# A change to a kernel

A Trainium2 kernel in raw Bass. Each change is traced through the code before it is run; then its result is given, and at the end why.

## The inputs

From the reference program:

~~~python
kernel_name = 'mk_decoder_postln_d1_seqx_r4_3c1b0a'
~~~

The reference program's inputs, by name, type and shape:

~~~text
x: float32 [16, 256, 256]
ctx_1024: float32 [16, 256, 256]
L0_attn_Wq: float32 [256, 256]
L0_attn_bq: float32 [256]
L0_attn_Wk: float32 [256, 256]
L0_attn_bk: float32 [256]
L0_attn_Wv: float32 [256, 256]
L0_attn_bv: float32 [256]
L0_attn_Wo: float32 [256, 256]
L0_attn_bo: float32 [256]
L0_xattn_in_proj_w: float32 [768, 256]
L0_xattn_in_proj_b: float32 [768]
L0_xattn_out_proj_w: float32 [256, 256]
L0_xattn_out_proj_b: float32 [256]
L0_ffn_router_weight: float32 [32, 256]
L0_ffn_router_bias: float32 [32]
L0_ffn_gate_w: float32 [32, 128, 256]
L0_ffn_up_w: float32 [32, 128, 256]
L0_ffn_down_w: float32 [32, 256, 128]
L0_ffn_shared_gate_w: float32 [256, 256]
L0_ffn_shared_up_w: float32 [256, 256]
L0_ffn_shared_down_w: float32 [256, 256]
~~~

## The kernel

This version passes the check below. Parts that the changes do not touch are left out, as marked.

~~~python
import numpy as np
import concourse.bass as bass
from concourse import mybir
from contextlib import ExitStack
P = 128
D = 256
DK = D // P
S = 256
T = S // P
H, HD = 16, 16
CH = 64
NP = H // 2
E, EI = 32, 128
GRP, GE = 4, E // 4
TOPK, TOPG = 4, 2
SH = 256
ROUTE_SCALE = 2.5
LN_EPS = 1e-5
BIG = 1e30
RW = D + 2
UNROLL = 8
ROWS = 16
# ... lines 23 to 29 stand in the diff
    "a_tanh", "a_v", "a_vo", "a_x1", "a_x1T", "a_x2", "a_x2T", "a_xbT", "a_yb", "a_z", "g_frs", "g_iota", "g_own",
    "g_pow1", "g_pow2", "g_row", "g_rs1", "g_rs2", "g_sum", "g_xc", "g_xc2", "ld_base", "ld_cT", "ld_const",
# ... lines 32 to 51 stand in the diff
        np.ones((P, P)),
        (p[:, None] // HD % 2 == np.arange(2)[None]),
        np.concatenate([((np.arange(62)[None] - 30) % 16 // 2 == 0) & (np.arange(62)[None] >= 30) &
                        (p[:, None] // CH == (a + np.arange(62)[None]) % 2) for a in range(2)], axis=1),
        np.concatenate([p[:, None] == 32 * q + np.arange(D)[None] // HD for q in range(4)], axis=1),
        np.tile(np.arange(E) * region + P + 1.0, (P, 1)),
        (p[:, None] <= np.arange(E)[None]),
        np.tile(np.arange(table), (P, 1)),
        p[:, None],
        n * TOPK + np.arange(blocks)[None, :] * P + p[:, None],
    ]
    at, out = 0, {}
    for name, a in zip(("ident", "before", "ones", "headmask", "denmask", "spread", "region", "upto", "blockno", "part", "nowhere"), parts):
        out[name] = (at, a.shape[1])
        at += a.shape[1]
    return out, np.concatenate([a.astype(np.float32) for a in parts], axis=1)
def build(nc, d, out):
    F32, I32 = mybir.dt.float32, mybir.dt.int32
    ALU, ACT, AX = mybir.AluOpType, mybir.ActivationFunctionType, mybir.AxisListType
# ... lines 71 to 77 stand in the diff
    base = nc.dram_tensor("base", (N, D), F32).ap()
    ctx = ExitStack()
    with ctx:
        def sb(name, shape, dt=F32):
            return ctx.enter_context(nc.sbuf_tensor(f"{name}_tile", shape, dt))
        def sem(name):
            return ctx.enter_context(nc.semaphore(name))
        bank = [ctx.enter_context(nc.psum_tensor(f"bank{b}", [P, 512], F32)) for b in range(8)]
        const = sb("const", [P, sum(w for _, w in CC.values())])
        def c(name, rows=P):
            at, w = CC[name]
            return const[0:rows, at:at + w]
# ... lines 90 to 98 left out
        w_flat = w_expert[:, :, :].rearrange("p e n -> p (e n)")
        w_attn = w_flat[:, E * 3 * D - DK * 4 * D:].rearrange("p (k j n) -> p k j n", k=DK, j=4)
        bo_rows = w_flat[0:1, DK * 3 * P:DK * 3 * P + 2 * D].rearrange("p (j n) -> p j n", j=2)
        rep = w_flat[:, 0:DK * 3 * P].rearrange("p (k j n) -> p k j n", k=DK, j=3)
# ... lines 103 to 108 left out
        counts = sb("counts", [E, 1])
        cnt_i = sb("cnt_i", [E, 1], I32)
        nblk = sb("nblk", [E, 1])
# ... lines 112 to 115 left out
        dest_id = sb("dest_id", [P, TOPK, T], I32)
# ... lines 117 to 164 left out
        row = sa("row", [P, TOPK, T, RW])
# ... lines 166 to 179 left out
        wraw = sa("wraw", [P, T, E])
        mine = sa("mine", [P, T, TOPK, E])
        key = sa("key", [P, T, E])
        slot = sa("slot", [P, T, 8])
        idx = sa("idx", [P, T, TOPK], I32)
        ctx_a.close()
# ... lines 186 to 192 stand in the diff
        idcol = [sb(f"idcol{u}", [P, 1], I32) for u in range(ROWS)]
        xbT = [sb(f"xbT{u}", [P, D]) for u in range(2)]
        gb = [sb(f"gb{u}", [P, EI]) for u in range(2)]
        hb1 = [sb(f"hb1_{u}", [P, EI]) for u in range(2)]
        hb = [sb(f"hb{u}", [P, EI]) for u in range(2)]
        hbT = [sb(f"hbT{u}", [P, EI]) for u in range(2)]
        yb = [sb(f"yb{u}", [P, D]) for u in range(YS)]
        base_sb = sb("base_sb", [P, TILES, D])
        f4 = [w_flat[:, u * TOPK * FT * D:(u + 1) * TOPK * FT * D].rearrange("p (k t d) -> p k t d", k=TOPK, t=FT)
# ... lines 202 to 207 left out
        SEM = {name: sem(name) for name in SEMAPHORES}
# ... lines 209 to 211 left out
        class Own:
            def __init__(self, e, name):
                self.e, self.name, self.n = e, name, 0
            def __call__(self, ins):
                self.n += 1
                ins.then_inc(SEM[self.name], 1)
# ... lines 218 to 229 stand in the diff
        def transpose(e, o, i):
            return e.transpose(o, i, ident)
        def pe_setup(e):
            e.wait_ge(SEM["ld_qk"], 16 * 2)
            for db in range(DK):
                for k in range(DK):
# ... lines 236 to 243 left out
            e.wait_ge(SEM["v_rep"], 1)
# ... lines 245 to 252 left out
        def pe_setup_out(e):
            e.wait_ge(SEM["ld_const"], 16 * 5)
            for j, (w, wi) in enumerate(((w_attn, 3), (w_cross, 3))):
# ... lines 256 to 258 left out
                m = e.matmul(bank[6][:, j * D:(j + 1) * D], c("ones", 1), bo_rows[:, j, :], start=False, stop=True)
            m.then_inc(SEM["p_setup"], 1)
        def pe_z(e, i):
            e.wait_ge(SEM["ld_xT"], 16 * (i + 1))
            after(e, SEM["a_pTb"], i - 1)
            after(e, SEM["v_key"], i - 3)
            after(e, SEM["v_mx"], i)
# ... lines 266 to 270 left out
        def pe_vo(e, i):
# ... lines 272 to 275 left out
            after(e, SEM["v_o"], i - 1)
# ... lines 277 to 297 left out
        def pe_av1(e, i):
            e.wait_ge(SEM["a_prT"], i + 1)
            e.wait_ge(SEM["a_vo"], i + 1)
            after(e, SEM["v_shb"], i)
# ... lines 302 to 306 left out
        def pe_x1T(e, i):
            e.wait_ge(SEM["a_x1"], i + 1)
            after(e, SEM["v_ve1"], min(i + 1, nseq))
# ... lines 310 to 313 left out
        def pe_k(e, i):
            e.wait_ge(SEM["ld_cT"], 16 * (i + 1))
            after(e, SEM["v_shb"], i)
# ... lines 317 to 341 left out
        def pe_scores2(e, i):
# ... lines 343 to 347 left out
            after(e, SEM["v_hs"], i - 2)
            for t in range(T):
                for hf in range(DK):
                    for a in range(2):
                        for j in range(4):
                            ch, rows = 2 * t + a, slice(32 * j, 32 * j + 32)
                            at = (t * DK + hf) * 2 * CH
                            m = e.matmul(bank[2 + j][a * CH:(a + 1) * CH, at:at + 2 * CH],
                                         qT[rows, hf, ch * CH:(ch + 1) * CH],
                                         kM[rows, hf, ch, :, :], start=True, stop=True)
            m.then_inc(SEM["p_s2"], 1)
        def pe_pTa(e, i):
            e.wait_ge(SEM["a_sha"], i + 1)
            after(e, SEM["v_shb"], min(i + 1, nseq))
# ... lines 362 to 366 left out
        def pe_pTb(e, i):
            e.wait_ge(SEM["a_shb"], i + 1)
            after(e, SEM["a_vo"], min(i + 2, nseq))
            after(e, SEM["v_acc"], i - 2)
            after(e, SEM["v_key"], i - 2)
            after(e, SEM["v_mx"], min(i + 2, nseq))
# ... lines 373 to 392 left out
        def pe_av2(e, i):
# ... lines 394 to 399 left out
            for t in range(T):
                for g in range(DK):
                    for a in range(2):
                        at = slice(g * S + t * P + a * CH, g * S + t * P + (a + 1) * CH)
                        for j in range(4):
                            m = e.matmul(bank[0][32 * j:32 * j + 32, at], vM[:, t, 4 * g + j, a * 2 * HD:(a + 1) * 2 * HD],
                                         own[t][:, 4 * g + j, a * CH:(a + 1) * CH], start=True, stop=True)
            m.then_inc(SEM["p_av2"], 1)
        def pe_spread(e, i):
            e.wait_ge(SEM["v_rden"], i + 1)
            after(e, SEM["v_rden"], min(i + 1, nseq))
            for t in range(T):
                for a in range(2):
                    for g in range(DK):
                        at = slice(g * S + t * P + a * CH, g * S + t * P + (a + 1) * CH)
                        for j in range(4):
                            dims = (2 * t + a) * D + g * P + 32 * j
                            m = e.matmul(bank[7][32 * j:32 * j + 32, at], c("spread")[:, dims:dims + 32], rden[i % 2][:, :],
                                         start=True, stop=True)
            m.then_inc(SEM["p_spread"], 1)
        def pe_out2(e, i):
            e.wait_ge(SEM["v_o"], i + 1)
            after(e, SEM["v_h1"], i - 1)
            after(e, SEM["v_ve2"], i)
# ... lines 424 to 428 left out
        def pe_x2T(e, i):
            e.wait_ge(SEM["a_x2"], i + 1)
            after(e, SEM["a_sc"], i)
            after(e, SEM["v_o"], min(i + 2, nseq))
# ... lines 433 to 446 left out
        def pe_gate(e, i):
            e.wait_ge(SEM["a_x2T"], i + 1)
            e.wait_ge(SEM["ld_w"], 16 * 3)
            after(e, SEM["v_h1"], i)
            after(e, SEM["v_ve2"], min(i + 2, nseq))
# ... lines 452 to 456 left out
        def pe_up(e, i):
# ... lines 458 to 460 left out
            after(e, SEM["v_hs"], i)
# ... lines 462 to 466 left out
        def pe_shared_out(e, i):
            e.wait_ge(SEM["v_hs"], i + 1)
# ... lines 469 to 471 left out
            after(e, SEM["v_acc"], i)
# ... lines 473 to 477 left out
        def pe_rank(e, i):
            e.wait_ge(SEM["v_msel"], i + 1)
            after(e, SEM["a_pTb"], min(i + 3, nseq))
            after(e, SEM["v_key"], i)
            f = lambda a: a[:, :, :].rearrange("p t x -> p (t x)")
            e.matmul(bank[1][:, 0:T * E], c("before"), f(msel), start=True, stop=False)
            m = e.matmul(bank[1][:, 0:T * E], c("ones"), f(macc), start=False, stop=True)
            m.then_inc(SEM["p_rank"], 1)
        def pe_tables(e):
            e.wait_ge(SEM["v_key"], nseq)
            e.wait_ge(SEM["v_acc"], nseq)
            e.matmul(bank[7][0:E, 0:1], macc[:, 0, :], c("ones")[:, 0:1], start=True, stop=True)\
                .then_inc(SEM["p_tab"], 1)
            e.wait_ge(SEM["v_nblk"], 1)
            e.matmul(bank[7][0:E, 1:2], c("upto", E), nblk[:, :], start=True, stop=True).then_inc(SEM["p_tab"], 1)
            e.wait_ge(SEM["v_onehot"], 1)
            e.matmul(bank[5][0:1, 0:TABLE], counts[:, :], onehot[:, :], start=True, stop=True)
# ... lines 495 to 501 stand in the diff
            n = number(b, u)
            e.wait_ge(SEM[f"ld_row{n % ROWS}"], 16 * (n // ROWS + 1))
            after(e, SEM["a_xbT"], n - 1)
            for k in range(DK):
                m = transpose(e, bank[u % 2][:, k * P:(k + 1) * P], rowsb[n % ROWS][:, k * P:(k + 1) * P])
            m.then_inc(SEM["p_xbT"], 1)
        def pe_gu(e, b, u, w):
            n = number(b, u)
            e.wait_ge(SEM["a_xbT"], n + 1)
# ... lines 511 to 517 stand in the diff
            e.wait_ge(SEM["v_hb"], n + 1)
            transpose(e, bank[4 + u % 2][:, 0:P], hb[u % 2][:, :]).then_inc(SEM["p_hbT"], 1)
        def pe_down(e, b, u, w):
# ... lines 521 to 534 stand in the diff
                e.dma_start(f4[u][:, :, :, :],
                            y[0:TOPK * N, :].rearrange("(k p j) d -> p k j d", k=TOPK, p=P)
                            [:, :, g * FT:(g + 1) * FT, :]).then_inc(SEM[f"ld_f{u}"], 16)
        def vec_out(e, ch):
            def sums(g):
                u, n = g % STEPS, g // STEPS + 1
                e.wait_ge(SEM[f"ld_f{u}"], 16 * n)
                ch(e.tensor_tensor(flat(f4[u][:, 0, :, :]), flat(f4[u][:, 0, :, :]), flat(f4[u][:, 1, :, :]), ALU.add))
                e.wait_ge(SEM["g_sum"], g + 1)
                e.tensor_tensor(flat(f4[u][:, 0, :, :]), flat(f4[u][:, 0, :, :]), flat(f4[u][:, 2, :, :]), ALU.add)\
                    .then_inc(SEM["v_sum"], 1)
                e.wait_ge(SEM["v_sum"], g + 1)
# ... lines 547 to 552 left out
                e.tensor_scalar(fve[u][:, :], fag[u][:, :, 1], LN_EPS, None, ALU.add).then_inc(SEM["v_fve"], 1)
            def means(g):
                u, n = g % STEPS, g // STEPS + 1
                e.wait_ge(SEM["g_frs"], g + 1)
                e.scalar_tensor_tensor(fnmr[u][:, :], fag[u][:, :, 0], -1.0, frs[u][:, :], ALU.mult, ALU.mult)\
                    .then_inc(SEM["v_nmr"], 1)
# ... lines 559 to 563 left out
        def pool_out(e):
            def sums(g):
# ... lines 566 to 569 left out
                e.tensor_tensor(flat(f4[u][:, 2, :, :]), flat(f4[u][:, 2, :, :]), flat(f4[u][:, 3, :, :]), ALU.add)\
                    .then_inc(SEM["g_own"], 1)
                e.wait_ge(SEM["g_own"], g + 1)
                e.tensor_tensor(flat(f4[u][:, 2, :, :]), flat(f4[u][:, 2, :, :]),
                                flat(base_sb[:, g * FT:(g + 1) * FT, :]), ALU.add).then_inc(SEM["g_sum"], 1)
            def power(g):
                u, n = g % STEPS, g // STEPS + 1
                e.wait_ge(SEM["v_fve"], g + 1)
# ... lines 578 to 583 left out
        def act_out(e):
            for g in range(GROUPS):
                u, n = g % STEPS, g // STEPS + 1
                e.wait_ge(SEM["v_nmr"], g + 1)
# ... lines 588 to 597 left out
        def _(e):
            pe_setup(e)
            e.wait_ge(SEM["v_setup"], 1)
            for t in range(nseq + 5):
# ... lines 602 to 607 left out
                if live(t):
                    if t == 0:
                        e.wait_ge(SEM["v_setup"], 2)
# ... lines 611 to 629 left out
                if live(t):
                    if t == 0:
                        e.wait_ge(SEM["v_setup"], 3)
# ... lines 633 to 644 left out
                    pe_x1T(e, t)
                if live(t - 1):
                    pe_spread(e, t - 1)
                if live(t):
                    pe_q(e, t)
                if live(t - 1):
# ... lines 651 to 677 stand in the diff
            e.wait_ge(SEM["p_z"], i + 1)
            after(e, SEM["p_s1"], i)
            for k in range(DK):
                m = e.activation(zT[:, k, :], bank[1][:, k * S:(k + 1) * S], ACT.Identity, bias=g_bias[:, k, 0:1])
            m.then_inc(SEM["a_z"], 1)
        def act_k(e, i):
            e.wait_ge(SEM["p_k"], i + 1)
            e.wait_ge(SEM["v_bk"], 1)
            after(e, SEM["p_s2"], i)
            for k in range(DK):
                for hh in range(2):
                    places = slice(0, 4, 3) if hh == 0 else slice(1, 3)
# ... lines 690 to 694 left out
        def act_v(e, i):
            e.wait_ge(SEM["p_v"], i + 1)
            after(e, SEM["p_av2"], i)
            for t in range(T):
                for hh in range(2):
                    for a in range(2):
                        rows = slice((a ^ hh) * CH, ((a ^ hh) + 1) * CH)
                        at = (2 * a + hh) * HD
                        m = e.activation(vM[rows, t, :, at:at + HD],
                                         bank[2][rows, t * D + hh * P:t * D + (hh + 1) * P].rearrange("p (n d) -> p n d", d=HD),
                                         ACT.Copy)
            m.then_inc(SEM["a_v"], 1)
        def act_vo(e, i):
            e.wait_ge(SEM["p_vo"], i + 1)
            e.wait_ge(SEM["v_r"], i + 1)
# ... lines 710 to 713 left out
        def act_tanh(e, i):
            e.wait_ge(SEM["p_s1"], i + 1)
            e.wait_ge(SEM["v_r"], i + 1)
            after(e, SEM["a_pr"], i)
            after(e, SEM["v_mx"], i)
# ... lines 719 to 722 left out
        def act_pr(e, i):
            e.wait_ge(SEM["v_mx"], i + 1)
            after(e, SEM["p_prT"], i)
            after(e, SEM["v_ve1"], i)
# ... lines 727 to 750 left out
        def act_sha(e, i):
            e.wait_ge(SEM["v_sha"], i + 1)
            f = sha[:, :, :].rearrange("p j x -> p (j x)")
            e.activation(f, f, ACT.Exp, scale=HD ** -0.5).then_inc(SEM["a_sha"], 1)
        def act_shb(e, i):
            e.wait_ge(SEM["v_shb"], i + 1)
# ... lines 757 to 770 left out
        def act_num(e, i):
            e.wait_ge(SEM["p_av2"], i + 1)
            after(e, SEM["p_out2"], i)
            after(e, SEM["v_o"], i)
# ... lines 775 to 783 left out
        def act_norm2(e, i):
# ... lines 785 to 787 left out
            after(e, SEM["v_acc"], i - 1)
# ... lines 789 to 792 left out
        def act_sc(e, i):
            e.wait_ge(SEM["p_router"], i + 1)
            after(e, SEM["v_msel"], i)
            after(e, SEM["v_route"], i)
            e.activation(sc[:, :, :].rearrange("p a b -> p (a b)"), bank[7][:, 0:T * E], ACT.Tanh, scale=0.5)\
                .then_inc(SEM["a_sc"], 1)
        def act_gates(e, i):
            e.wait_ge(SEM["p_sg"], i + 1)
            after(e, SEM["p_shout"], i)
            after(e, SEM["v_h1"], i)
            after(e, SEM["v_hs"], i)
            e.activation(hs[:, :, :].rearrange("p a b -> p (a b)"), bank[6][:, :], ACT.Tanh, scale=0.5)\
                .then_inc(SEM["a_hg"], 1)
        def act_xbT(e, b, u):
            n = number(b, u)
            e.wait_ge(SEM["p_xbT"], n + 1)
            after(e, SEM["p_gu"], n - 1)
            copy(e, xbT[u % 2][:, :], bank[u % 2][:, 0:D], "a_xbT")
        def act_gb(e, b, u):
            n = number(b, u)
            e.wait_ge(SEM["p_gu"], n + 1)
            after(e, SEM["v_hb"], n - 1)
            e.activation(gb[u % 2][:, :], bank[2 + u % 2][:, 0:EI], ACT.Tanh, scale=0.5).then_inc(SEM["a_gb"], 1)
        def act_yb(e, b, u):
            n = number(b, u)
            e.wait_ge(SEM["p_down"], n + 1)
            after(e, SEM[f"st_y{n % YS}"], 16 * (n // YS))
            e.activation(yb[n % YS][:, :], bank[6 + u % 2][:, 0:D], ACT.Copy, scale=rowsb[n % ROWS][:, D:D + 1])\
                .then_inc(SEM["a_yb"], 1)
        @blk.scalar
        def _(e):
            e.wait_ge(SEM["v_setup"], 1)
# ... lines 825 to 862 left out
                    act_norm2(e, t - 2)
            e.wait_ge(SEM["v_tab"], 1)
            act_xbT(e, 0, 0)
            act_xbT(e, 0, 1)
            act_gb(e, 0, 0)
            act_xbT(e, 0, 2)
# ... lines 869 to 883 stand in the diff
            after(e, SEM["a_tanh"], i)
            after(e, SEM["a_vo"], i)
            after(e, SEM["v_mx"], i)
            for t in range(T):
                m = e.tensor_scalar(r_sb[:, t:t + 1], bank[(0, 7)[t]][:, D:D + 1],
                                    c_bqbk[:, 0:1], None, ALU.add)
            ch(m)
            e.tensor_scalar(r_half[:, :], r_sb[:, :], 0.5, None, ALU.mult)
            e.tensor_scalar(r_neg[:, :], r_sb[:, :], -1.0, None, ALU.mult).then_inc(SEM["v_r"], 1)
        def vec_th(e, i, ch):
            e.wait_ge(SEM["a_tanh"], i + 1)
            t1, t2 = t12[:, 0, :, :], t12[:, 1, :, :]
            for t in range(T):
                m = e.scalar_tensor_tensor(t1[:, t, :], bank[1][:, t * S:(t + 1) * S], r_neg[:, t:t + 1], t1[:, t, :],
                                           ALU.max, ALU.add)
            ch(m)
            f = lambda a: a.rearrange("p a b -> p (a b)")
            ch(e.scalar_tensor_tensor(f(t1), f(t2), 1.5, f(t1), ALU.mult, ALU.add))
            ch(e.tensor_reduce(mx[:, :], t1, AX.X, ALU.max))
            e.tensor_scalar(nmx[:, :], mx[:, :], -0.1, None, ALU.mult).then_inc(SEM["v_mx"], 1)
        def stats(e, ch, stats, aggr, neg, ve, told, src):
# ... lines 905 to 910 left out
            e.tensor_scalar(neg[:, :], aggr[:, :, 0], -1.0, None, ALU.mult)
            e.tensor_scalar(ve[:, :], aggr[:, :, 1], LN_EPS, None, ALU.add).then_inc(SEM[told], 1)
        def vec_x1(e, i, ch):
# ... lines 914 to 919 left out
            for t in range(T):
                m = e.scalar_tensor_tensor(xc[:, t, :], bank[5][:, t * D:(t + 1) * D], den[:, t:t + 1],
                                           xc[:, t, :], ALU.mult, ALU.add)
            ch(m)
            stats(e, ch, st1, ag1, neg1, ve1, "v_ve1", xc)
        def vec_mxa(e, i, ch):
# ... lines 926 to 929 left out
            m.then_inc(SEM["v_mxa"], 1)
        def vec_sha(e, i, ch):
            e.wait_ge(SEM["v_mxa"], i + 1)
# ... lines 933 to 936 left out
            for j in range(4):
                most = mxa[:, j, :].rearrange("p (c o) -> p c o", o=1).to_broadcast([P, 4, CH])
                m = e.tensor_tensor(sha[:, j, :].rearrange("p (b c) -> p b c", c=CH),
                                    bank[2 + j][:, 0:0 + 4 * CH].rearrange("p (a b) -> p a b", b=CH),
                                    most, ALU.subtract)
            m.then_inc(SEM["v_sha"], 1)
        def vec_mxb(e, i, ch):
# ... lines 944 to 947 left out
            m.then_inc(SEM["v_mxb"], 1)
        def vec_shb(e, i, ch):
            e.wait_ge(SEM["v_mxb"], i + 1)
# ... lines 951 to 954 left out
            for j in range(4):
                most = mxb[i % 2][:, j, :].rearrange("p (c o) -> p c o", o=1).to_broadcast([P, 4, CH])
                m = e.tensor_tensor(shb[:, j, :].rearrange("p (b c) -> p b c", c=CH),
                                    bank[2 + j][:, 256:256 + 4 * CH].rearrange("p (a b) -> p a b", b=CH),
                                    most, ALU.subtract)
            m.then_inc(SEM["v_shb"], 1)
        def vec_rden(e, i, ch):
            e.wait_ge(SEM["p_den"], i + 1)
            after(e, SEM["p_spread"], i - 1)
            e.reciprocal(rden[i % 2][:, :], bank[7][:, 0:CH]).then_inc(SEM["v_rden"], 1)
        def vec_o(e, i, ch):
# ... lines 966 to 968 left out
            e.tensor_tensor(f, bank[7][:, :], f, ALU.mult).then_inc(SEM["v_o"], 1)
        def vec_x2(e, i, ch):
# ... lines 971 to 973 left out
            ch(e.tensor_tensor(f, bank[6][:, :], f, ALU.add))
            after(e, SEM["a_x2"], i - 1)
            after(e, SEM["g_rs2"], i - 1)
            stats(e, ch, st2, ag2, neg2[i % 2], ve2[i % 2], "v_ve2", xc2[i % 2])
        def vec_route(e, i, ch):
            e.wait_ge(SEM["a_sc"], i + 1)
            after(e, SEM["v_msel"], i)
            ch(e.tensor_scalar(sc[:, :, :], sc[:, :, :], 0.5, 0.5, ALU.mult, ALU.add))
            rb = bias_router[:, :].rearrange("p (a b) -> p a b", a=1).to_broadcast([P, T, E])
            ch(e.tensor_tensor(sfc[:, :, :], sc[:, :, :], rb, ALU.add))
# ... lines 984 to 987 left out
            ch(e.tensor_tensor(gs[:, :, 0:GRP], g8[:, :, :, 0], g8[:, :, :, 1], ALU.add))
# ... lines 989 to 996 left out
            for t in range(T):
                m = e.tensor_tensor(tmp[:, t, 0:E].rearrange("p (a b) -> p a b", a=GRP),
                                    sfc[:, t, :].rearrange("p (a b) -> p a b", a=GRP),
                                    gsel[:, t, :].rearrange("p (a b) -> p a b", b=1).to_broadcast([P, GRP, GE]),
                                    ALU.mult)
            ch(m)
            ch(e.tensor_scalar(tmp[:, :, 0:E], tmp[:, :, 0:E], 0.0, None, ALU.add))
# ... lines 1004 to 1006 left out
            ch(e.tensor_copy(ev[:, :, 0:TOPK], em[:, :, 0:TOPK]))
            for t in range(T):
                m = e.match_replace(er[:, t, :], ev[:, t, :], tmp[:, t, :], BIG)
            m.then_inc(SEM["v_route"], 1)
        def vec_choice(e, i, ch):
            e.wait_ge(SEM["v_route"], i + 1)
            after(e, SEM["p_rank"], i)
            after(e, SEM["v_key"], i)
            ch(e.tensor_scalar(msel[:, :, :], er[:, :, 0:E], BIG, None, ALU.is_ge))
            for t in range(1, T):
                ch(e.tensor_tensor(macc[:, t, :], macc[:, t - 1, :], msel[:, t - 1, :], ALU.add))
            ch(e.tensor_tensor(wraw[:, :, :], sc[:, :, :], msel[:, :, :], ALU.mult))
            ch(e.tensor_reduce(wsum[:, :], wraw[:, :, :], AX.X, ALU.add))
            ch(e.tensor_scalar(wsum[:, :], wsum[:, :], 1e-20, None, ALU.add))
            ch(e.reciprocal(wsum[:, :], wsum[:, :]))
            for t in range(T):
                m = e.tensor_scalar(wraw[:, t, :], wraw[:, t, :], wsum[:, t:t + 1], 0.5 * ROUTE_SCALE,
                                    ALU.mult, ALU.mult)
            m.then_inc(SEM["v_msel"], 1)
        def vec_hs1(e, i, ch):
            e.wait_ge(SEM["a_hg"], i + 1)
            f = hs[:, :, :].rearrange("p a b -> p (a b)")
            e.scalar_tensor_tensor(f, f, 1.0, bank[6][:, :], ALU.add, ALU.mult).then_inc(SEM["v_h1"], 1)
        def vec_hs2(e, i, ch):
            e.wait_ge(SEM["p_su"], i + 1)
            e.wait_ge(SEM["v_h1"], i + 1)
            f = hs[:, :, :].rearrange("p a b -> p (a b)")
            e.tensor_tensor(f, f, bank[3][:, :], ALU.mult).then_inc(SEM["v_hs"], 1)
        def vec_key(e, i, ch):
# ... lines 1036 to 1038 left out
            ch(e.tensor_tensor(key[:, :, :], rank, start, ALU.add))
            ch(e.tensor_tensor(macc[:, 0, :], macc[:, T - 1, :], msel[:, T - 1, :], ALU.add))
            ch(e.tensor_tensor(key[:, :, :], key[:, :, :], msel[:, :, :], ALU.mult))
# ... lines 1042 to 1044 left out
            ch(e.tensor_tensor(mine[:, :, :, :],
                               key[:, :, :].rearrange("p t (k x) -> p t k x", k=1).to_broadcast([P, T, TOPK, E]),
                               slot[:, :, 0:TOPK].rearrange("p t (k x) -> p t k x", x=1).to_broadcast([P, T, TOPK, E]),
                               ALU.is_equal))
            ch(e.tensor_tensor(mine[:, :, :, :], mine[:, :, :, :],
                               wraw[:, :, :].rearrange("p t (k x) -> p t k x", k=1).to_broadcast([P, T, TOPK, E]),
                               ALU.mult))
            after(e, SEM["st_rowa"], 16 * TOPK * i)
            after(e, SEM["st_rowb"], 16 * TOPK * i)
            e.wait_ge(SEM["g_row"], i + 1)
            e.tensor_scalar(idx[:, :, :], slot[:, :, 0:TOPK], -1.0, None, ALU.add).then_inc(SEM["v_idx1"], 1)
            e.tensor_scalar(row[:, :, :, D + 1].bitcast(I32), row[:, :, :, D + 1].bitcast(I32), float(T), None, ALU.add)
            e.tensor_reduce(row[:, :, :, D].rearrange("p k t -> p t k"), mine[:, :, :, :], AX.X, ALU.add)\
                .then_inc(SEM["v_key"], 1)
        def vec_acc(e, i, ch):
            e.wait_ge(SEM["p_shout"], i + 1)
            e.wait_ge(SEM["a_x2"], i + 1)
            after(e, SEM["st_base"], 16 * i)
            for t in range(T):
                m = e.scalar_tensor_tensor(acc_sb[:, t, :], bank[0][:, t * D:(t + 1) * D], 0.5, x2[i % 2][:, t, :],
                                           ALU.mult, ALU.add)
            m.then_inc(SEM["v_acc"], 1)
        def vec_tables(e, ch):
            e.wait_ge(SEM["p_tab"], 1)
            ch(e.tensor_copy(counts[:, :], bank[7][0:E, 0:1]))
            ch(e.tensor_scalar(cnt_i[:, :], counts[:, :], float(P - 1), None, ALU.add))
            ch(e.tensor_scalar(cnt_i[:, :], cnt_i[:, :], 7, None, ALU.logical_shift_right))
            e.tensor_copy(nblk[:, :], cnt_i[:, :]).then_inc(SEM["v_nblk"], 1)
            e.wait_ge(SEM["p_tab"], 2)
            ch(e.tensor_copy(upto[:, :], bank[7][0:E, 1:2]))
            e.tensor_tensor(start[:, :], upto[:, :], nblk[:, :], ALU.subtract)
            ch(e.tensor_scalar(past[:, :], c("blockno", E), upto[:, 0:1], None, ALU.is_ge))
            e.scalar_tensor_tensor(onehot[:, :], c("blockno", E), start[:, 0:1], past[:, :], ALU.is_ge, ALU.subtract)\
                .then_inc(SEM["v_onehot"], 1)
            e.wait_ge(SEM["p_tab"], 3)
            ch(e.tensor_tensor(tab[:, 0, :], c("blockno", 1), bank[6][0:1, TABLE:2 * TABLE], ALU.subtract))
            e.tensor_scalar(tab[:, 1, :], bank[6][0:1, 0:TABLE], float(E - 1), None, ALU.min)
            ch(e.tensor_scalar(tab[:, 2, :], bank[5][0:1, 0:TABLE], float(-P), None, ALU.add))
# ... lines 1083 to 1100 stand in the diff
        def vec_hb(e, b, u):
            n = number(b, u)
            e.wait_ge(SEM["a_gb"], n + 1)
            e.scalar_tensor_tensor(hb1[u % 2][:, :], gb[u % 2][:, :], 1.0, bank[2 + u % 2][:, 0:EI],
                                   ALU.add, ALU.mult).then_inc(SEM["v_hb1"], 1)
            e.wait_ge(SEM["v_hb1"], n + 1)
            after(e, SEM["p_hbT"], n - 1)
            e.tensor_tensor(hb[u % 2][:, :], hb1[u % 2][:, :], bank[2 + u % 2][:, EI:2 * EI], ALU.mult)\
                .then_inc(SEM["v_hb"], 1)
        def vec_idx(e, n):
            e.wait_ge(SEM[f"ld_row{n % ROWS}"], 16 * (n // ROWS + 1))
            after(e, SEM[f"st_y{n % YS}"], 16 * ((n - ROWS) // YS + 1))
            e.tensor_tensor(idcol[n % ROWS][:, :], rowsb[n % ROWS][:, D + 1:RW].bitcast(I32), away[:, n:n + 1],
                            ALU.max).then_inc(SEM["v_idx"], 1)
        def vec_hbT(e, b, u):
            n = number(b, u)
            e.wait_ge(SEM["p_hbT"], n + 1)
            after(e, SEM["p_down"], n - 1)
            e.tensor_copy(hbT[u % 2][:, :], bank[4 + u % 2][:, 0:EI]).then_inc(SEM["v_hbT"], 1)
        @blk.vector
        def _(e):
            ch = Own(e, "v_own")
            e.memset(half_neg[:, :], -0.5).then_inc(SEM["v_const"], 1)
            e.memset(zrow[:, :], 0.0).then_inc(SEM["v_zrow"], 1)
            e.wait_ge(SEM["v_zrow"], 1)
            e.wait_ge(SEM["ld_qk"], 16 * 2)
            for k in range(DK):
                for j, b in enumerate((b_attn[:, k, 0:1], b_attn[:, k, 2:3], b_attn[:, k, 3:4])):
                    m = e.tensor_scalar(rep[:, k, j, :], zrow[:, 0:P], b, None, ALU.add)
            m.then_inc(SEM["v_rep"], 1)
# ... lines 1131 to 1133 left out
            e.tensor_copy(g_bias[:, :, :], bank[4][:, 0:4].rearrange("p (j k) -> p k j", j=2)).then_inc(SEM["v_setup"], 1)
            e.wait_ge(SEM["p_setup"], 2)
            e.tensor_copy(g_vo[:, :, 0:D], bank[5][:, :].rearrange("p (a b) -> p a b", a=DK))
            e.tensor_copy(c_bqbk[:, :], bank[6][:, 0:1]).then_inc(SEM["v_setup"], 1)
# ... lines 1138 to 1145 left out
            ch(e.tensor_copy(row[:, :, :, D + 1].bitcast(I32), dest_id[:, :, :]))
            e.wait_ge(SEM["ld_const"], 16 * 5)
            for k in range(DK):
                for hh in range(2):
                    m = e.tensor_scalar(bk_masked[:, k, hh:hh + 1], c("headmask")[:, hh:hh + 1], b_cross[:, k, 1:2], None,
                                        ALU.mult)
            m.then_inc(SEM["v_bk"], 1)
            for t in range(nseq + 5):
# ... lines 1154 to 1163 left out
                if live(t):
                    vec_th(e, t, ch)
                    if t == 0:
                        e.wait_ge(SEM["p_setup"], 3)
                        e.tensor_copy(c_out[:, :, :].rearrange("p a b -> p (a b)"), bank[6][:, :])\
                            .then_inc(SEM["v_setup"], 1)
# ... lines 1170 to 1187 left out
                if live(t - 1):
                    vec_x2(e, t - 1, ch)
            vec_tables(e, ch)
            e.wait_ge(SEM["v_tab"], 1)
            for n in range(2):
                vec_idx(e, n)
# ... lines 1194 to 1208 stand in the diff
            after(e, SEM["a_x1"], i)
            after(e, SEM["g_rs1"], i)
            after(e, SEM["v_ve1"], i)
            for t in range(T):
                m = e.tensor_tensor(xc[:, t, :], x_sb[:, t, :], c_out[:, 0, :], ALU.add)
            m.then_inc(SEM["g_xc"], 1)
        def pool_rs1(e, i):
            e.wait_ge(SEM["v_ve1"], i + 1)
# ... lines 1217 to 1219 left out
            e.tensor_tensor(nmr1[:, :], neg1[:, :], rs1[:, :], ALU.mult).then_inc(SEM["g_rs1"], 1)
        def pool_rs2(e, i):
            e.wait_ge(SEM["v_ve2"], i + 1)
# ... lines 1223 to 1225 left out
            e.tensor_tensor(nmr2[:, :], neg2[i % 2][:, :], rs2[:, :], ALU.mult).then_inc(SEM["g_rs2"], 1)
        def pool_row(e, i):
            e.wait_ge(SEM["a_x2"], i + 1)
            after(e, SEM["st_rowa"], 16 * TOPK * i)
            after(e, SEM["st_rowb"], 16 * TOPK * i)
            for k in range(TOPK):
                m = e.tensor_copy(row[:, k, :, 0:D], x2[i % 2][:, :, :])
            m.then_inc(SEM["g_row"], 1)
        def pool_xc2(e, i):
# ... lines 1235 to 1237 left out
            after(e, SEM["v_ve2"], i - 1)
            for t in range(T):
                m = e.tensor_tensor(xc2[i % 2][:, t, :], x1[:, t, :], c_out[:, 1, :], ALU.add)
            m.then_inc(SEM["g_xc2"], 1)
        def pool_scattera(e, i):
            e.wait_ge(SEM["v_key"], i + 1)
            after(e, SEM["p_s2"], min(i + 4, nseq))
            for k in range(TOPK):
                e.indirect_dma_start(routed, bass.IndirectOffsetOnAxis(ap=idx[:, 0, k:k + 1], axis=0),
                                     row[:, k, 0, :], None).then_inc(SEM["st_rowa"], 16)
        def pool_scatterb(e, i):
            e.wait_ge(SEM["v_key"], i + 1)
            after(e, SEM["p_s2"], min(i + 4, nseq))
            for k in range(TOPK):
                e.indirect_dma_start(routed, bass.IndirectOffsetOnAxis(ap=idx[:, 1, k:k + 1], axis=0),
                                     row[:, k, 1, :], None).then_inc(SEM["st_rowb"], 16)
        @blk.gpsimd
        def _(e):
            e.iota(dest_id[:, :, :], [[N, TOPK], [1, T]], base=-T, channel_multiplier=TILES).then_inc(SEM["g_iota"], 1)
            e.wait_ge(SEM["v_setup"], 3)
            e.wait_ge(SEM["v_const"], 1)
# ... lines 1259 to 1273 left out
            for n in range(BLOCKS):
                e.wait_ge(SEM["a_yb"], n + 1)
                e.wait_ge(SEM["v_idx"], n + 1)
                e.indirect_dma_start(y, bass.IndirectOffsetOnAxis(ap=idcol[n % ROWS][:, :], axis=0), yb[n % YS][:, :],
                                     None).then_inc(SEM[f"st_y{n % YS}"], 16)
            pool_out(e)
        @blk.sync
        def _(e):
            def load_xT(e, i):
# ... lines 1283 to 1285 left out
                e.dma_start(xT[:, :, :], d["xT"][bass.ds(i, 1), :, :].rearrange("a p (k s) -> p (a k) s", k=DK))\
                    .then_inc(SEM["ld_xT"], 16)
            def load_x(e, i):
                after(e, SEM["g_xc"], i)
                e.dma_start(x_sb[:, :, :], d["x"][bass.ds(i, 1), :, :].rearrange("a (t p) d -> p (a t) d", p=P))\
                    .then_inc(SEM["ld_x"], 16)
            def load_c(e, i):
                after(e, SEM["p_k"], i)
                after(e, SEM["p_v"], i)
                e.dma_start(cT[:, :, :, :, :].rearrange("p k t a s -> p (k t a s)"),
                            d["ctxT"][bass.ds(i, 1), :, :].rearrange("a p s -> p (a s)"))\
                    .then_inc(SEM["ld_cT"], 16)
            def store_acc(e, i):
                e.wait_ge(SEM["v_acc"], i + 1)
                e.dma_start(base.rearrange("(p j) d -> p j d", p=P)[:, i * T:(i + 1) * T, :], acc_sb[:, :, :])\
                    .then_inc(SEM["st_base"], 16)
            def load_rest(e, i):
                if i == 0:
                    e.wait_ge(SEM["v_setup"], 3)
                    e.wait_ge(SEM["v_zrow"], 1)
                    e.dma_start(routed.rearrange("(e r) w -> r e w", e=E)[0:P, :, :],
                                zrow[:, :].rearrange("p (e w) -> p e w", e=1).to_broadcast([P, E, RW]))\
                        .then_inc(SEM["st_zrow"], 16)
                share = E // nseq * 3 * D
                e.dma_start(w_flat[:, bass.ds(i * share, share)],
                            d["w_expert"].rearrange("p e n -> p (e n)")[:, bass.ds(i * share, share)])\
# ... lines 1312 to 1326 left out
            for t in range(nseq + 5):
                if live(t) and t > 0:
                    load_xT(e, t)
                if live(t) and t > 0:
                    load_x(e, t)
                if live(t) and t > 0:
                    load_c(e, t)
                if live(t - 5):
# ... lines 1335 to 1350 stand in the diff
            sync_out(e)
_SHARED = ("w_attn", "b_attn", "b_cross", "bo_rows", "w_cross", "bias_router", "w_router", "w_shared_in",
           "w_shared_out", "w_expert")
def layouts(i):
    f = lambda n: np.asarray(i[n])
    rows = lambda w: w.reshape(DK, P, *w.shape[1:]).swapaxes(0, 1)
# ... lines 1357 to 1360 left out
    gu = gu.transpose(2, 0, 1).reshape(DK, P, E, 2 * EI).transpose(1, 2, 0, 3).reshape(P, E, 2 * D)
    return {
# ... lines 1363 to 1365 left out
        "w_attn": np.stack([rows(f("L0_attn_Wq")), rows(f("L0_attn_Wk")), rows(f("L0_attn_Wv")),
                            rows(f("L0_attn_Wo").T)], axis=2),
        "b_attn": np.stack([rows(f("L0_attn_bq")), rows(f("L0_attn_bk")), rows(f("L0_attn_bv")),
                            rows(ib[2 * D:])], axis=2),
        "b_cross": np.stack([rows(ib[:D]), rows(ib[D:2 * D])], axis=2),
        "bo_rows": np.stack([f("L0_attn_bo"), f("L0_xattn_out_proj_b")])[None],
        "w_cross": np.stack([rows(ip[:D].T), rows(ip[D:2 * D].T), rows(ip[2 * D:].T),
                             rows(f("L0_xattn_out_proj_w").T)], axis=2),
        "bias_router": np.tile(f("L0_ffn_router_bias"), (P, 1)),
        "w_router": rows(f("L0_ffn_router_weight").T),
        "w_shared_in": rows(np.concatenate([f("L0_ffn_shared_gate_w"), f("L0_ffn_shared_up_w")], axis=0).T),
        "w_shared_out": rows(f("L0_ffn_shared_down_w").T),
# ... lines 1378 to 1392 left out
~~~

## The check

Each version is built for the chip and then run in the instruction-level simulator with its race detector on. The run must end, and the outputs must be finite and agree with the reference within bounds. A version can fail by a data race, a semaphore race, a deadlock, NaN or inf, wrong values, a read of memory that it has not written, or a refusal by the build. The simulator fills memory that was never written with NaN and refuses most reads of bytes that still belong to an earlier tile.

## Change 1, to the kernel above

~~~diff
--- before.py
+++ after.py
@@ -23,7 +23,6 @@
 YS = 4
 FT = 2
 STEPS = 8
-WORD = 6
 VW = 2 * 2 * HD
 SEMAPHORES = (
     "a_gb", "a_hg", "a_k", "a_norm", "a_num", "a_pTa", "a_pTb", "a_pr", "a_prT", "a_q", "a_sc", "a_sha", "a_shb",
@@ -32,20 +31,19 @@
     "ld_qk", "ld_vo", "ld_w", "ld_we", "ld_x", "ld_xT", "p_av1", "p_av2", "p_den", "p_down", "p_gu", "p_hbT", "p_k",
     "p_out2", "p_pTa", "p_pTb", "p_prT", "p_q", "p_rank", "p_router", "p_s1", "p_s2", "p_setup", "p_sg", "p_shout",
     "p_spread", "p_su", "p_tab", "p_v", "p_vo", "p_x1T", "p_x2T", "p_xbT", "p_z", "st_base", "st_rowa", "st_rowb",
-    "st_zrow", "v_acc", "v_bk", "v_const", "v_fve", "v_h1", "v_hb", "v_hb1", "v_hbT", "v_hs", "v_idx", "v_idx1",
-    "v_key", "v_msel", "v_mx", "v_mxa", "v_mxb", "v_nblk", "v_nmr", "v_o", "v_onehot", "v_own", "v_r", "v_rden",
-    "v_rep", "v_route", "v_setup", "v_sha", "v_shb", "v_sum", "v_tab", "v_ve1", "v_ve2", "v_zrow",
+    "st_zrow", "v_acc", "v_adr", "v_bk", "v_const", "v_fve", "v_h1", "v_hb", "v_hb1", "v_hbT", "v_hs", "v_idx",
+    "v_idx1", "v_key", "v_msel", "v_mx", "v_mxa", "v_mxb", "v_nblk", "v_nmr", "v_o", "v_onehot", "v_own", "v_r",
+    "v_rden", "v_rep", "v_route", "v_setup", "v_sha", "v_shb", "v_sum", "v_tab", "v_ve1", "v_ve2", "v_zrow",
     *(f"{n}{u}" for n in ("ld_f", "st_out") for u in range(STEPS)),
     *(f"ld_row{u}" for u in range(ROWS)), *(f"st_y{u}" for u in range(YS)))
 def shapes(nseq):
     n = nseq * S
-    blocks = n * TOPK // P + E
-    blocks = -(-blocks // UNROLL) * UNROLL
+    blocks = (n * TOPK + E * (P - 1)) // P
     return n, P + n, blocks
 def constants(nseq):
     n, region, blocks = shapes(nseq)
     p = np.arange(P)
-    table = blocks + UNROLL
+    table = -(-blocks // UNROLL) * UNROLL
     parts = [
         np.eye(P),
         (p[:, None] < p[None, :]),
@@ -71,7 +69,7 @@
     nseq = d["x"].shape[0]
     N, REGION, BLOCKS = shapes(nseq)
     CC, _ = constants(nseq)
-    TABLE = BLOCKS + UNROLL
+    TABLE = CC["blockno"][1]
     TILES = N // P
     routed = nc.dram_tensor("routed", (E * REGION, RW), F32).ap()
     y = nc.dram_tensor("y", (TOPK * N + BLOCKS * P, D), F32).ap()
@@ -186,7 +184,6 @@
         past = sb("past", [E, TABLE])
         tab = sb("tab", [1, 4, TABLE])
         tab_i = sb("tab_i", [1, 2, TABLE], I32)
-        words = sb("words", [1, BLOCKS // UNROLL, 2], I32)
         onehot = sb("onehot", [E, TABLE])
         away = sb("away", [P, BLOCKS], I32)
         rowsb = [sb(f"rowsb{u}", [P, RW]) for u in range(ROWS)]
@@ -218,12 +215,11 @@
                 self.e.wait_ge(SEM[self.name], self.n)
         def number(turn, u):
             return turn * UNROLL + u
-        def experts(e, turn):
-            out = []
-            for j in range(2):
-                w = e.value_load(words[0:1, bass.ds(turn, 1), j], min_val=0, max_val=E ** WORD - 1)
-                out += [w // E ** v % E for v in range(WORD)]
-            return out
+        def values(engine, row, n):
+            _, v = nc.values_load_multi_w_load_instructions(
+                tab_i[0:1, row, n:n + UNROLL], engines=[engine], min_val=0, max_val=(E * REGION - P, (E - 1) * 3 * D)[row],
+                skip_runtime_bounds_check_because="the table is clamped to the experts and their regions for any counts")
+            return {n + u: v[u] for u in range(UNROLL)}
         blk = ctx.enter_context(nc.Block())
         def live(i):
             return 0 <= i < nseq
@@ -495,7 +491,7 @@
             e.matmul(bank[6][0:1, 0:TABLE], c("ones", E)[:, 0:1], past[:, :], start=True, stop=True)
             e.matmul(bank[6][0:1, TABLE:2 * TABLE], nblk[:, :], past[:, :], start=True, stop=True)\
                 .then_inc(SEM["p_tab"], 1)
-            e.wait_ge(SEM["v_tab"], 1)
+            e.wait_ge(SEM["v_adr"], 1)
             e.matmul(bank[5][:, 0:BLOCKS], c("ones", 1), tab[:, 3, 0:BLOCKS], start=True, stop=True)\
                 .then_inc(SEM["p_tab"], 1)
         def pe_xbT(e, b, u):
@@ -511,7 +507,7 @@
             after(e, SEM["v_hb"], n - 1)
             for k in range(DK):
                 m = e.matmul(bank[2 + u % 2][:, 0:2 * EI], xbT[u % 2][:, k * P:(k + 1) * P],
-                             w_flat[:, bass.ds(w * 3 * D + k * D, D)], start=k == 0, stop=k == DK - 1)
+                             w_flat[:, bass.ds(w + k * D, D)], start=k == 0, stop=k == DK - 1)
             m.then_inc(SEM["p_gu"], 1)
         def pe_hbT(e, b, u):
             n = number(b, u)
@@ -521,14 +517,14 @@
             n = number(b, u)
             e.wait_ge(SEM["v_hbT"], n + 1)
             after(e, SEM["a_yb"], n - 1)
-            e.matmul(bank[6 + u % 2][:, 0:D], hbT[u % 2][:, :], w_flat[:, bass.ds(w * 3 * D + 2 * D, D)],
+            e.matmul(bank[6 + u % 2][:, 0:D], hbT[u % 2][:, :], w_flat[:, bass.ds(w + 2 * D, D)],
                      start=True, stop=True).then_inc(SEM["p_down"], 1)
         GROUPS = TILES // FT
         def flat(a):
             return a.rearrange("p t d -> p (t d)")
         def sync_out(e):
             for a in range(YS):
-                e.wait_ge(SEM[f"st_y{a}"], 16 * BLOCKS // YS)
+                e.wait_ge(SEM[f"st_y{a}"], 16 * ((BLOCKS - 1 - a) // YS + 1))
             for g in range(GROUPS):
                 u = g % STEPS
                 after(e, SEM[f"st_out{u}"], 16 * (g // STEPS))
@@ -651,27 +647,28 @@
                     pe_out2(e, t - 1)
             pe_tables(e)
             e.wait_ge(SEM["ld_we"], 16 * nseq)
-            first = experts(e, 0)
+            e.wait_ge(SEM["v_tab"], 1)
+            w = values(mybir.EngineType.PE, 1, 0)
             pe_xbT(e, 0, 0)
             pe_xbT(e, 0, 1)
-            pe_gu(e, 0, 0, first[0])
+            pe_gu(e, 0, 0, w[0])
             pe_xbT(e, 0, 2)
-            pe_gu(e, 0, 1, first[1])
+            pe_gu(e, 0, 1, w[1])
             pe_xbT(e, 0, 3)
-            pe_gu(e, 0, 2, first[2])
+            pe_gu(e, 0, 2, w[2])
             pe_hbT(e, 0, 0)
-            for turn in range(BLOCKS // UNROLL):
-                b = turn
-                w = experts(e, turn)
-                for u in range(UNROLL):
-                    left = BLOCKS - number(b, u)
-                    if left > 4:
-                        pe_xbT(e, b, u + 4)
-                    if left > 3:
-                        pe_gu(e, b, u + 3, w[u + 3])
-                    if left > 1:
-                        pe_hbT(e, b, u + 1)
-                    pe_down(e, b, u, w[u])
+            for n in range(BLOCKS):
+                b, u = n // UNROLL, n % UNROLL
+                left = BLOCKS - n
+                if n % UNROLL == UNROLL // 2 and left > UNROLL // 2:
+                    w.update(values(mybir.EngineType.PE, 1, n + UNROLL // 2))
+                if left > 4:
+                    pe_xbT(e, b, u + 4)
+                if left > 3:
+                    pe_gu(e, b, u + 3, w[n + 3])
+                if left > 1:
+                    pe_hbT(e, b, u + 1)
+                pe_down(e, b, u, w.pop(n))
         def copy(e, o, i, done):
             e.activation(o, i, ACT.Copy).then_inc(SEM[done], 1)
         def act_z(e, i):
@@ -869,15 +866,14 @@
             act_gb(e, 0, 1)
             act_xbT(e, 0, 3)
             act_gb(e, 0, 2)
-            for turn in range(BLOCKS // UNROLL):
-                b = turn
-                for u in range(UNROLL):
-                    left = BLOCKS - number(b, u)
-                    if left > 4:
-                        act_xbT(e, b, u + 4)
-                    if left > 3:
-                        act_gb(e, b, u + 3)
-                    act_yb(e, b, u)
+            for n in range(BLOCKS):
+                b, u = n // UNROLL, n % UNROLL
+                left = BLOCKS - n
+                if left > 4:
+                    act_xbT(e, b, u + 4)
+                if left > 3:
+                    act_gb(e, b, u + 3)
+                act_yb(e, b, u)
             act_out(e)
         def vec_r(e, i, ch):
             e.wait_ge(SEM["p_vo"], i + 1)
@@ -1083,18 +1079,8 @@
             e.scalar_tensor_tensor(tab[:, 3, :], tab[:, 0, :], float(P), tab[:, 2, :], ALU.mult, ALU.subtract)
             ch(e.scalar_tensor_tensor(tab[:, 0, :], tab[:, 0, :], float(P), tab[:, 2, :], ALU.mult, ALU.min))
             ch(e.scalar_tensor_tensor(tab[:, 0, :], tab[:, 1, :], float(REGION), tab[:, 0, :], ALU.mult, ALU.add))
-            ch(e.tensor_scalar(tab_i[:, 0, :], tab[:, 0, :], float(P), None, ALU.add))
-            ch(e.tensor_copy(tab_i[:, 1, :], tab[:, 1, :]))
-            for j in range(2):
-                for v in reversed(range(WORD)):
-                    at = j * WORD + v
-                    x = tab_i[:, 1, at:at + BLOCKS - UNROLL + 1:UNROLL]
-                    if v == WORD - 1:
-                        ch(e.tensor_copy(words[:, :, j], x))
-                    else:
-                        ch(e.tensor_scalar(words[:, :, j], words[:, :, j], 5, None, ALU.logical_shift_left))
-                        ch(e.tensor_tensor(words[:, :, j], words[:, :, j], x, ALU.bitwise_or))
-            e.nop().then_inc(SEM["v_tab"], 1)
+            e.tensor_scalar(tab_i[:, 0, :], tab[:, 0, :], float(P), None, ALU.add).then_inc(SEM["v_adr"], 1)
+            e.tensor_scalar(tab_i[:, 1, :], tab[:, 1, :], float(3 * D), None, ALU.mult).then_inc(SEM["v_tab"], 1)
             e.wait_ge(SEM["p_tab"], 4)
             ch(e.scalar_tensor_tensor(away[:, :], bank[5][:, 0:BLOCKS], c("part")[:, 0:1], c("nowhere"),
                                       ALU.is_gt, ALU.mult))
@@ -1194,15 +1180,15 @@
             vec_hb(e, 0, 0)
             vec_hb(e, 0, 1)
             vec_hbT(e, 0, 0)
-            for b in range(BLOCKS // UNROLL):
-                for u in range(UNROLL):
-                    left = BLOCKS - number(b, u)
-                    if left > 2:
-                        vec_hb(e, b, u + 2)
-                    if left > 1:
-                        vec_hbT(e, b, u + 1)
-                    if left > 2:
-                        vec_idx(e, number(b, u + 2))
+            for n in range(BLOCKS):
+                b, u = n // UNROLL, n % UNROLL
+                left = BLOCKS - n
+                if left > 2:
+                    vec_hb(e, b, u + 2)
+                if left > 1:
+                    vec_hbT(e, b, u + 1)
+                if left > 2:
+                    vec_idx(e, n + 2)
             vec_out(e, ch)
         def pool_xc(e, i):
             e.wait_ge(SEM["ld_x"], 16 * (i + 1))
@@ -1335,16 +1321,17 @@
                     store_acc(e, t - 5)
                 if live(t - 1):
                     load_rest(e, t - 1)
-            e.wait_ge(SEM["v_tab"], 1)
+            e.wait_ge(SEM["v_adr"], 1)
             e.wait_ge(SEM["st_zrow"], 16)
             e.wait_ge(SEM["st_rowa"], 16 * TOPK * nseq)
             e.wait_ge(SEM["st_rowb"], 16 * TOPK * nseq)
             for n in range(BLOCKS):
-                at = e.value_load(tab_i[0:1, 0, n:n + 1], min_val=0, max_val=E * REGION - P)
+                if n % UNROLL == 0:
+                    at = values(mybir.EngineType.SP, 0, n)
                 if n >= ROWS:
                     e.wait_ge(SEM["p_xbT"], n - ROWS + 1)
                     e.wait_ge(SEM[f"st_y{n % YS}"], 16 * ((n - ROWS) // YS + 1))
-                e.dma_start(rowsb[n % ROWS][:, :], routed[bass.ds(at, P), :]).then_inc(SEM[f"ld_row{n % ROWS}"], 16)
+                e.dma_start(rowsb[n % ROWS][:, :], routed[bass.ds(at[n], P), :]).then_inc(SEM[f"ld_row{n % ROWS}"], 16)
                 if n == ROWS:
                     e.wait_ge(SEM["st_base"], 16 * nseq)
                     e.dma_start(base_sb[:, :, :], base.rearrange("(p j) d -> p j d", p=P)).then_inc(SEM["ld_base"], 16)
~~~

### Trace

**Step 1. The diff, hunk by hunk.**
1. `WORD` goes.
2. Semaphore `v_adr` is added. `blocks` becomes `(n*TOPK + E*(P-1)) // P`. The table width becomes blocks rounded up to 8.
3. `TABLE` is read from `CC["blockno"]`.
4. Tile `words` goes, so later SBUF tiles shift.
5. `experts` becomes `values`, an 8-wide load from `tab_i`.
6. `pe_tables` waits `v_adr` before the matmul into bank 5.
7. `pe_gu` and `pe_down` use `w` as a ready column offset.
8. `sync_out` has a new count per `st_y`.
9. The PE, ACT and DVE loops run over `n`.
10. `vec_tables` writes `tab_i` row 0 with `v_adr` and row 1 with `v_tab`.
11. SP waits `v_adr` and loads eight addresses at a time.

**Step 2. Block count.** With n = 256·nseq, blocks = (1024·nseq + 4064)//128 = 8·nseq + 31. The exact number needed is the sum of ceil(c/128) over 32 experts. Each ceil is at most (c+127)/128, so the sum is at most the floor of the new formula. No routed row can be left without a block. Taking nseq = 16 as an example gives BLOCKS = 159 and TABLE = 160 (before: 160 and 168). For any nseq the count is 7 modulo 8, so TABLE = BLOCKS + 1.

**Step 3. Shapes that follow.** `blockno` has 160 columns, and `past`, `tab`, `tab_i` and `onehot` have TABLE = 160. The bank 6 matmuls write 0:160 and 160:320, inside 512 fp32. `away`, `c("nowhere")` and `bank[5][:, 0:BLOCKS]` are all 159 wide, and `tab[:, 3, 0:BLOCKS]` is inside 160. The DRAM tensor `y` has TOPK·N + 159·128 rows. The largest `nowhere` value is TOPK·N + 158·128 + 127, the last row, so it stays in bounds.

**Step 4. Expert loads on PE.** `values(PE, 1, 0)` gives keys 0..7, and the prologue uses 0, 1, 2. At n=0, `w[3]` is used and 0 popped. At n=3, `w[6]`. At n=4 the condition holds and 8..15 are loaded before `w[7]`; n=5 uses `w[8]`, present. At that point keys 4..15 are live, twelve values. The removed code also kept twelve expert values per turn.

The tail: n=148 loads 152..159, slice 152:160, exactly the end of the table. n=155 has left = 4 and uses `w[158]`. At n=156 left = 3, so no load of 160.. occurs and no `pe_gu` follows. Pops of 156, 157 and 158 succeed. No missing key and no slice past the table.

**Step 5. SP loads.** At n = 0, 8, ..., 152 the slice is n:n+8, the last being 152:160. Keys 152..158 are used and 159 is spare. Is column 159 written? `tab_i[:, 0, :]` and `tab_i[:, 1, :]` are written whole from full-width `tab` rows, so yes.

**Step 6. Value ranges.** For an unused block, `past` sums to 32 and row 1 clamps to 31. `onehot` is 1-1 = 0 there, so `tab[:,2]` is -128. The min gives -128, plus 31·REGION plus 128 gives 31·REGION, which lies in [0, E·REGION-P]. Row 1 is at most 31·768 = 23808. `pe_gu` reaches 23808+256+256 = 24320 and `pe_down` 23808+512+256 = 24576 = 32·768, the end of `w_flat`. The products are below 2^24, so fp32 internal arithmetic is exact. `w + k*D` equals the old `w*3*D + k*D`.

**Step 7. Ordering of tab_i.** DVE: `ch(...)` on the final `tab[:,0]`, then row 0 with `then_inc(SEM["v_adr"], 1)`, then row 1 with `v_tab`. Row 1 reads `tab[:,1]`, written without its own wait; the `ch` of the following `tab[:,2]` instruction and the later ones wait on instructions behind it in the queue. The Trainium skill's PSUM page calls the VectorE queue strict FIFO, and several waited instructions lie between, so the write is past by then.
SP reads row 0 after `wait_ge(SEM["v_adr"], 1)`. It may overlap the DVE write of row 1, but those bytes start 640 B further on and are disjoint. PE reads row 1 after `wait_ge(SEM["v_tab"], 1)`, attached to its writer.

**Step 8. The earlier bank 5 matmul.** It reads `tab[:,3]`, written before two `ch` waits that precede the `v_adr` instruction. `bank[5][0:1]` was read by the `tab[:,2]` instruction under `ch`, also before `v_adr`. Could DVE still be on bank 5 when PE writes? Row 0 and row 1 touch SBUF only, and the `away` read waits `p_tab` 4. Then `pe_hbT` for u=1 writes bank 5; it waits `v_hb` 2, incremented after `away` in DVE order, and `away` is under `ch`. No collision.

**Step 9. PE start and ACT.** `pe_xbT` writes banks 0 and 1 after `v_tab` and `pe_tables`' waits on `v_acc` and `v_key`. `pe_down` writes bank 6, last read by `tab[:,0]` and `tab[:,1]` before `v_adr`. ACT still waits `v_tab`. `v_adr` and `v_tab` each have one increment, so no wait can be met by another source.

**Step 10. Shifted tiles.** `past`, `tab` and the tiles after them follow `ctx_a.close()`, so they share bytes with phase-one tiles. They shrink by 32 B for each of eight table rows, plus `words` and one `away` column. Does the shift put a DVE-written table over `row` or `idx`, which scatters may still read? The tables now end earlier than before, and `row` and `idx` stand far down the `sa` list. `rowsb` is filled by SP only after `st_rowa` and `st_rowb` reach their full counts. `xbT`, `gb`, `hb`, `idcol` and `yb` are written downstream of `ld_row`. Most of the `sa` list is left out, so the exact overlap is not added up.

**Step 11. Does SP start too early with v_adr?** Only the row 1 multiply and the removed packing lay between the two signals, and neither touches phase-one tiles. The PE and DVE phase-one work precedes `v_adr` through `p_tab` 3.

**Step 12. Loops and counts.** `st_y0`: n = 0..156, 40 stores, and (158)//4+1 = 40. `st_y3`: 3..155, 39 stores, and 155//4+1 = 39. The old `16*BLOCKS//YS` would be 636 and wrong; the new one matches. DVE: `vec_hb` and `vec_idx` reach n+2 = 158 at left = 3, `vec_hbT` reaches 158 at left = 2. ACT: `xbT` and `gb` end at 158, `act_yb` at 158. Pool loops `range(BLOCKS)`. `b, u` with u+4 up to 11 gives `number` = n+4, and 8 is even so bank parity holds. SP at n ≥ 16 waits `p_xbT` n-15 and the earlier `st_y`, both reached.

**Step 13. The multi-value helper.** Whether its arguments and register use suit the builder is not shown. SP may hold sixteen values while `at` is rebound. The Trainium skill does not give a register count.

**Step 14. Forecast.** No fault follows from the printed lines. The riskiest new access is the SP load of `tab_i` row 0 beside the DVE write of row 1, closed by `.then_inc(SEM["v_adr"], 1)` on row 0's writer and disjoint bytes. The remaining risk is the helper's build behaviour. The version is expected to pass.

Verdict before the run: it passes the check (chance of passing: 84 in 100).

### Result

The version passed the check. It also gave the right result on a Trainium2 chip.

## Why change 1 passed

A near version was refused by the build:

~~~text
AssertionError: matmul with a register-addressed operand needs every operand at partition 0; out starts at partition 64
  line 1391, in kernel: build(nc, d, out)
  line 600, in build: @blk.tensor
  line 661, in _: pe_gu(e, 0, 0, w[0])
  line 513, in pe_gu: m = e.matmul(bank[2 + u % 2][h * HALF:(h + 1) * HALF, 0:2 * EI],
~~~

From that version to this one (the hunks that bear on the fault; 14 others are left out):

~~~diff
--- before.py
+++ after.py
@@ -510,8 +507,6 @@
             after(e, SEM["v_hb"], n - 1)
             for k in range(DK):
-                for h in range(2):
-                    m = e.matmul(bank[2 + u % 2][h * HALF:(h + 1) * HALF, 0:2 * EI],
-                                 xbT[u % 2][:, k * P + h * HALF:k * P + (h + 1) * HALF],
-                                 w_flat[:, bass.ds(w[h] + k * D, D)], start=k == 0, stop=k == DK - 1)
+                m = e.matmul(bank[2 + u % 2][:, 0:2 * EI], xbT[u % 2][:, k * P:(k + 1) * P],
+                             w_flat[:, bass.ds(w + k * D, D)], start=k == 0, stop=k == DK - 1)
             m.then_inc(SEM["p_gu"], 1)
         def pe_hbT(e, b, u):
@@ -523,8 +518,6 @@
             e.wait_ge(SEM["v_hbT"], n + 1)
             after(e, SEM["a_yb"], n - 1)
-            for h in range(2):
-                m = e.matmul(bank[6 + u % 2][h * HALF:(h + 1) * HALF, 0:D], hbT[u % 2][:, h * HALF:(h + 1) * HALF],
-                             w_flat[:, bass.ds(w[h] + 2 * D, D)], start=True, stop=True)
-            m.then_inc(SEM["p_down"], 1)
+            e.matmul(bank[6 + u % 2][:, 0:D], hbT[u % 2][:, :], w_flat[:, bass.ds(w + 2 * D, D)],
+                     start=True, stop=True).then_inc(SEM["p_down"], 1)
         GROUPS = TILES // FT
         def flat(a):
~~~

The riskiest access is the matmul in `pe_gu`. Its moving operand, `w_flat[:, bass.ds(w + k * D, D)]`, is addressed by a register, because `w` is a value loaded at run time. The builder's message states the deciding rule: with a register-addressed operand, every operand must sit at partition 0.

Here the output is `bank[2 + u % 2][:, 0:2 * EI]` and the stationary operand is `xbT[u % 2][:, k * P:(k + 1) * P]`. Both start at partition 0, as does `w_flat`. `pe_down` has the same form with `bank[6 + u % 2][:, 0:D]`.

The near version looped `for h in range(2)` and wrote `bank[2 + u % 2][h * HALF:(h + 1) * HALF, 0:2 * EI]`. At h = 1 the output starts at partition 64, which is what the message reports from `pe_gu(e, 0, 0, w[0])`. Its `pe_down` had the same half-height output, but the build stopped earlier, so that was not run.

The smaller block count also holds. The code gives 8·nseq + 31 blocks, an upper bound on the sum of rounded-up expert counts. The `st_y` waits follow the uneven store counts through `16 * ((BLOCKS - 1 - a) // YS + 1)`, and the padded `TABLE` keeps the last load of eight inside `tab_i`.

The trace in hindsight. The forecast was right. Steps 2, 4, 5 and 12 decided it: block bound, live keys, last slice and `st_y` counts. The example of nseq = 16 recounts to 159 blocks, a table of 160, and 40 and 39 stores.

The trace never checked the start partition of the register-addressed matmul operands, the rule that refused the near version. Step 10 rested on the left-out tile list. Step 13 left the helper open; the build accepted it, with twelve values live on PE.

To carry over. When a matmul operand is addressed by a register and the block shape changes, check that the output and both inputs all start at partition 0. When the block count stops being a multiple of the ring size, recount each ring semaphore's final value.
